# A change to a kernel

A Trainium2 kernel in raw Bass. Each change is traced through the code before it is run; then its result is given, and at the end why.

## The inputs

From the reference program:

~~~python
kernel_name = 'mk_xattn_seq_d1_seqx_r2_3ba68d'
~~~

The reference program's inputs, by name, type and shape:

~~~text
x: float32 [2, 2048, 512]
ctx_1024: float32 [2, 154, 512]
mask_BxS2_ik0: int32 [2, 154]
L0_xattn_ln0_w: float32 [512]
L0_xattn_ln0_b: float32 [512]
L0_xattn_qkv_w: float32 [1536, 512]
L0_xattn_sa_proj_w: float32 [512, 512]
L0_xattn_ln1_w: float32 [512]
L0_xattn_ln1_b: float32 [512]
L0_xattn_q_w: float32 [512, 512]
L0_xattn_k_w: float32 [512, 512]
L0_xattn_v_w: float32 [512, 512]
L0_xattn_ca_proj_w: float32 [512, 512]
L0_xattn_ln2_w: float32 [512]
L0_xattn_ln2_b: float32 [512]
L0_xattn_fc1_w: float32 [2048, 512]
L0_xattn_fc1_b: float32 [2048]
L0_xattn_fc2_w: float32 [512, 2048]
L0_xattn_fc2_b: float32 [512]
~~~

## The kernel

This version passes the check below. Parts that the changes do not touch are left out, as marked.

~~~python
import math
from contextlib import ExitStack
import concourse.bass as bass
from concourse import mybir
P = 128
ALU = mybir.AluOpType
ACT = mybir.ActivationFunctionType
F32 = mybir.dt.float32
F32R = mybir.dt.float32r
I32 = mybir.dt.int32
AX_X = mybir.AxisListType.X
HEAD_DIM = 32
HEADS_PER_GROUP = P // HEAD_DIM
TOK = 512
SUB = TOK // P
EPS = 1e-5
MASK_BIAS = -10000.0
class Memory:
    def __init__(self, nc, stack, phase):
        self.nc, self.stack, self.phase, self.sems = nc, stack, phase, []
# ... lines 21 to 24 left out
    def sbuf(self, name, shape, dtype=F32):
        return self.stack.enter_context(self.nc.sbuf_tensor(f"{self.phase}_{name}", shape, dtype))
    def psum(self, name, shape):
        return self.stack.enter_context(self.nc.psum_tensor(f"{self.phase}_{name}", shape, F32))
    def sem(self, name):
        self.sems.append(self.nc.alloc_semaphore(f"{self.phase}_{name}"))
        return self.sems[-1]
def wait_alone(eng, sem, value, passed):
    eng.wait_ge(sem, value)
    eng.sem_inc(passed, 1)
# ... lines 35 to 39 left out
def make_identity(nc, pool, identity, ident_done):
    nc.gpsimd.memset(identity[:], 0.0).then_inc(ident_done, 1)
    pool.wait_ge(ident_done, 1)
    nc.gpsimd.affine_select(out=identity[:], in_=identity[:], compare_op=ALU.not_equal, fill=1.0, base=0,
                            pattern=[[-1, P]], channel_multiplier=1).then_inc(ident_done, 1)
# ... lines 45 to 66 left out
        identity = m.sbuf("identity", [P, P])
# ... lines 68 to 90 left out
        turned = m.psum("turned", [P, n_turned, TOK])
# ... lines 92 to 96 left out
        ident_done = m.sem("ident_done")
        waits_passed = m.sem("waits_passed")
# ... lines 99 to 435 left out
    second = first = 0
# ... lines 437 to 440 left out
    sum_ready = {}
# ... lines 442 to 463 left out
        start, _, what = min(ready, key=lambda choice: choice[1]) if ready else min(choices)
# ... lines 465 to 489 left out
def attention_phase(nc, name, q_t, k_t, v, out, keys, tiles_per_stage, mask_rows=None):
    tokens = q_t.shape[2]
    batches = k_t.shape[2] // keys
    features = q_t.shape[1]
    groups_per_batch = features // P
    r_tiles = tiles_per_stage
    span = r_tiles * TOK
    stages_per_group = tokens // batches // span
    groups = batches * groups_per_batch
    stages = groups * stages_per_group
    heads = HEADS_PER_GROUP
    scale = 1.0 / math.sqrt(HEAD_DIM)
    masked = mask_rows is not None
    base = 3 * HEAD_DIM
    score_rows = base + (2 if masked else 0)
    exp_rows = score_rows + 2
    long = keys >= TOK
    n_k = -(-keys // P)
# ... lines 508 to 514 left out
        items = [(a, s, k0) for a in range(heads) for s in range(r_tiles * SUB) for k0 in range(0, keys, TOK)]
    else:
        items = [(a, s, 0) for a in range(heads) for s in range(0, r_tiles * SUB, 2)]
    parts = 1 if long else 2
    ring = 3 if long else 2
    n_items = len(items)
    per_head = n_items // heads
    n_reads = n_items + 1
    n_max = heads * r_tiles * SUB
    n_turned = n_max if n_max <= 32 else P
    p_slots = 8 if long else 4
# ... lines 526 to 530 left out
    n_sums = len(sum_ends)
    pool_ops = []
    for n, (a, b) in enumerate(sum_ends):
        pool_ops += [("pair", p) for p in range(a, b + 1)] + [("sum", n)] * (b > a)
    pair_slots = 4
# ... lines 536 to 546 left out
        at = 2 * sum_ends[p][1] + sum_lag
# ... lines 548 to 556 left out
    at = schedule.index(("first", n_parts - 1, 1))
    for _ in range(2):
# ... lines 559 to 564 left out
        at, (what, n, of) = schedule.index(after), job
# ... lines 566 to 573 left out
        last_sum = [job for job in schedule if job[0] == "add_up" and job[1] == (r + 1) * sums_per_tile - 1][0]
        of = last_sum[2]
# ... lines 576 to 583 left out
    tail += [(what, r, 0) for r in range(r_tiles) for what in ("take_weighted", "take_total", "divide")
             if (what, r, -1) in schedule]
# ... lines 586 to 589 left out
        what, number, of = job
# ... lines 591 to 600 left out
            if what == "second" and number == heads * (steps - n_k + tiles[-1]) + heads - 1:
                traffic.append((n, "k", j, of))
            if what == "weigh" and number == steps - n_k + tiles[-1]:
# ... lines 604 to 606 left out
    with ExitStack() as stack:
        m = Memory(nc, stack, name)
        k_move = m.sbuf("k_move", [P, heads, keys], F32R)
        k_hold = m.sbuf("k_hold", [P, heads, keys], F32R)
        q_hold = m.sbuf("q_hold", [P, heads, span], F32R)
        q_move = m.sbuf("q_move", [P, 2, heads, span], F32R)
        v_sb = m.sbuf("v_sb", [P, n_k, P])
        expo = m.sbuf("expo", [P, p_slots, heads, TOK])
        pair_sum = m.sbuf("pair_sum", [P, pair_slots, heads, TOK])
        ones = m.sbuf("ones", [P, HEAD_DIM])
        identity = m.sbuf("identity", [P, P])
        part_max = m.sbuf("part_max", [P, n_max, keys // TOK]) if long else None
        row_max = m.sbuf("row_max", [P, n_turned])
        max_high = m.sbuf("max_high", [n_max, P], F32R)
        max_low = m.sbuf("max_low", [n_max, P], F32R)
        sums = m.sbuf("sums", [P, TOK])
        inverse = m.sbuf("inverse", [P, TOK])
        unscaled = m.sbuf("unscaled", [P, TOK])
        mean = m.sbuf("mean", [P, 2, TOK])
        first = m.psum("first", [P, ring, TOK])
        second = m.psum("second", [P, ring, TOK])
        weighted = m.psum("weighted", [P, n_acc, TOK])
        total = m.psum("total", [P, n_acc, TOK])
        ident_done = m.sem("ident_done")
        first_constants = m.sem("first_constants")
        second_constants = m.sem("second_constants")
        k_move_loaded = [m.sem(f"k_move_loaded{h}") for h in range(len(head_sets))]
        k_hold_loaded = [m.sem(f"k_hold_loaded{j}") for j in range(len(sets))]
        v_loaded = [m.sem(f"v_loaded{j}") for j in range(len(sets))]
        q_hold_loaded = [m.sem(f"q_hold_loaded{h}") for h in range(len(head_sets))]
        q_move_loaded = m.sem("q_move_loaded")
        max_loaded = m.sem("max_loaded")
        first_done = m.sem("first_done")
        first_read = m.sem("first_read")
        row_max_done = m.sem("row_max_done")
        turned = m.sem("turned")
        max_high_done = m.sem("max_high_done")
        second_done = m.sem("second_done")
        exp_done = m.sem("exp_done")
        pool_done = m.sem("pool_done")
        weighted_done = m.sem("weighted_done")
        total_done = m.sem("total_done")
        sums_read = m.sem("sums_read")
        weighted_read = m.sem("weighted_read")
        inverse_done = m.sem("inverse_done")
        mean_done = m.sem("mean_done")
        out_stored = [m.sem(f"out_stored{u}") for u in range(2)]
        waits_passed = m.sem("waits_passed")
        def ge(eng, sem, value, alone=False):
            if isinstance(value, int) and value <= 0:
                return
            if alone and not isinstance(value, int):
                wait_alone(eng, sem, value, waits_passed)
            else:
                eng.wait_ge(sem, value)
        k_count = 16 * (3 + masked)
        n_constants = 2 + masked
        with nc.Block() as block:
            @block.sync
            def _(sp):
                def stacked(dst, src, parts, rows, cols, sem):
                    for j, part in enumerate(parts):
                        sp.dma_start(dst[j * HEAD_DIM:(j + 1) * HEAD_DIM].bitcast(F32),
                                     src[part, rows, cols].rearrange("(a d) t -> d a t", d=HEAD_DIM)).then_inc(sem, 16)
                def group_of(g):
                    return g // groups_per_batch, g % groups_per_batch
                def mask_of(b, n_heads, k0, n):
                    return mask_rows[b, :, k0:k0 + n].unsqueeze(1).to_broadcast([2, n_heads, n])
                def load_k_move(g, h):
                    b, group = group_of(g)
                    a, n = head_sets[h][0], len(head_sets[h])
                    stacked(k_move[:, a:a + n], k_t, (0, 0, 1), bass.ds(group * P + a * HEAD_DIM, n * HEAD_DIM),
                            bass.ds(b * keys, keys), k_move_loaded[h])
                    if masked:
                        sp.dma_start(k_move[base:base + 2, a:a + n].bitcast(F32), mask_of(b, n, 0, keys)).then_inc(
                            k_move_loaded[h], 16)
                def load_k_hold(g, j):
                    b, group = group_of(g)
                    k0, n = sets[j][0] * width, len(sets[j]) * width
                    stacked(k_hold[:, :, k0:k0 + n], k_t, (0, 0, 1), bass.ds(group * P, P),
                            bass.ds(b * keys + k0, n), k_hold_loaded[j])
                    if masked:
                        sp.dma_start(k_hold[base:base + 2, :, k0:k0 + n].bitcast(F32), mask_of(b, heads, k0, n)).then_inc(
                            k_hold_loaded[j], 16)
                def load_v(g, j):
                    b, group = group_of(g)
                    k0, n = sets[j][0], len(sets[j])
                    sp.dma_start(v_sb[0:width, k0:k0 + n],
                                 v[bass.ds(b * keys + k0 * width, n * width), bass.ds(group * P, P)]
                                 .rearrange("(k p) d -> p k d", p=width)).then_inc(v_loaded[j], 16)
                def query_slice(i, r=0, n=span):
                    b, group = group_of(i // stages_per_group)
                    return group, bass.ds(b * (tokens // batches) + (i % stages_per_group) * span + r * TOK, n)
                def load_q_hold(i, h):
                    group, cols = query_slice(i)
                    a, n = head_sets[h][0], len(head_sets[h])
                    stacked(q_hold[:, a:a + n], q_t, (0, 1, 0), bass.ds(group * P + a * HEAD_DIM, n * HEAD_DIM), cols,
                            q_hold_loaded[h])
                def load_q_move(i):
                    group, cols = query_slice(i)
                    stacked(q_move[:, i % 2], q_t, (0, 1, 0), bass.ds(group * P, P), cols, q_move_loaded)
                def load_max(i):
                    ge(sp, first_read, n_reads * (i + 1), alone=True)
                    for row, src in ((score_rows, max_high), (score_rows + 1, max_low)):
                        sp.dma_start(q_move[row:row + 1, i % 2].rearrange("o a (s t) -> o (a s) t", t=P).bitcast(F32),
                                     src[:].bitcast(F32)).then_inc(max_loaded, 16)
                def store_out(i, r):
                    n = i * r_tiles + r
                    ge(sp, mean_done, n + 1, alone=True)
                    group, cols = query_slice(i, r, TOK)
                    sp.dma_start(out[bass.ds(group * P, P), cols], mean[:, r % n_acc]).then_inc(out_stored[r % n_acc], 16)
# ... lines 718 to 805 left out
            def _(pe):
                def first_pass(i, part):
# ... lines 808 to 815 left out
                    if long:
                        mm = nc.tensor.matmul(first[:, n % ring],
# ... lines 818 to 820 left out
                    else:
                        mm = nc.tensor.matmul(first[:, n % ring, half * keys:(half + 1) * keys],
# ... lines 823 to 826 left out
                def turn_max(i):
                    ge(pe, row_max_done, i + 1)
                    nc.tensor.transpose(first[0:n_turned, 0, 0:P], row_max[:], identity[:]).then_inc(turned, 1)
                def second_pass(i, n):
# ... lines 831 to 839 left out
                    held = n - ring if n >= ring else (heads * steps - 1 - n) // ring * ring + n - heads * steps
# ... lines 841 to 844 left out
                def weigh(i, t):
# ... lines 846 to 853 left out
                    for a in range(heads):
                        cols = slice(a * HEAD_DIM, (a + 1) * HEAD_DIM)
                        mm = nc.tensor.matmul(weighted[cols, r % n_acc], v_sb[0:width, k, cols],
                                              expo[0:width, t % p_slots, a], start=k == 0, stop=k == n_k - 1)
                    mm.then_inc(weighted_done, 1)
                def add_up(i, p):
                    r, k = p // sums_per_tile, p % sums_per_tile
                    a, b = sum_ends[p]
                    op = pool_ops.index(("sum", p) if b > a else ("pair", a))
                    slot = a % pair_slots
                    if k == 0:
                        ge(pe, sums_read, i * r_tiles + r - n_acc + 1)
                    ge(pe, pool_done, len(pool_ops) * i + op + 1)
                    for a in range(heads):
                        cols = slice(a * HEAD_DIM, (a + 1) * HEAD_DIM)
                        mm = nc.tensor.matmul(total[cols, r % n_acc], ones[0:width], pair_sum[0:width, slot, a],
                                              start=k == 0, stop=k == sums_per_tile - 1)
                    mm.then_inc(total_done, 1)
# ... lines 872 to 901 left out
            def _(act):
                def exponential(i, n):
                    t, a = n // heads, n % heads
                    if a == 0:
                        ge(act, weighted_done, steps * i + t - p_slots + 1)
                        if t % 2 == 0:
                            last = (t - p_slots) // 2 % (r_tiles * pairs)
                            ge(act, pool_done,
                               len(pool_ops) * (i - (t < p_slots)) + pool_ops.index(("pair", last)) + 1)
                    ge(act, second_done, heads * steps * i + n + 1)
                    nc.scalar.activation(expo[0:width, t % p_slots, a], second[0:width, n % ring], ACT.Exp,
                                         scale=scale).then_inc(exp_done, 1)
                def take_weighted(i, r):
                    n = i * r_tiles + r
                    ge(act, weighted_done, steps * i + n_k * (r + 1))
                    ge(act, mean_done, n)
                    nc.scalar.activation(unscaled[:], weighted[:, r % n_acc], ACT.Copy).then_inc(weighted_read, 1)
# ... lines 919 to 938 left out
            def _(dve):
                if masked:
                    nc.vector.memset(q_hold[base:base + 2].bitcast(F32), 1.0).then_inc(first_constants, 1)
                nc.vector.memset(row_max[:], 0.0).then_inc(first_constants, 1)
                nc.vector.memset(ones[:], 1.0).then_inc(first_constants, 1)
                dve.wait_ge(first_constants, n_constants)
                def maxima(i, n):
                    a, s, k0 = items[n]
                    ge(dve, first_done, n_items * i + n + 1)
                    if long:
# ... lines 949 to 951 left out
                        nc.vector.tensor_reduce(part_max[:, a * r_tiles * SUB + s, k:k + 1], first[:, n % ring],
                                                AX_X, ALU.max).then_inc(first_read, 1)
                    else:
                        if n == 0:
                            ge(dve, turned, i)
                        at = a * r_tiles * SUB + s
                        nc.vector.tensor_reduce(
                            row_max[:, at:at + 2], first[:, n % ring, 0:2 * keys].rearrange("p (s k) -> p s k", k=keys),
                            AX_X, ALU.max).then_inc(first_read if n < n_items - 1 else row_max_done, 1)
                def split_max(i):
                    if long:
                        ge(dve, first_read, n_reads * i + n_items)
                        ge(dve, turned, i)
                        nc.vector.tensor_reduce(row_max[:, 0:n_max], part_max[:], AX_X, ALU.max).then_inc(row_max_done, 1)
                    ge(dve, max_loaded, 32 * i)
                    ge(dve, turned, i + 1)
                    nc.vector.tensor_copy(max_high[:], first[0:n_max, 0, 0:P]).then_inc(max_high_done, 1)
                    ge(dve, max_high_done, i + 1)
                    nc.vector.tensor_tensor(max_low[:], first[0:n_max, 0, 0:P], max_high[:].bitcast(F32),
                                            ALU.subtract).then_inc(first_read, 1 if long else 2)
                def divide(i, r, part):
                    n = i * r_tiles + r
                    if part < 2:
                        ge(dve, sums_read, n + 1)
                        ge(dve, mean_done, n)
                        cols = slice(part * (TOK // 2), (part + 1) * (TOK // 2))
                        nc.vector.reciprocal(inverse[:, cols], sums[:, cols]).then_inc(inverse_done, 1)
                    else:
                        u = r % n_acc
                        ge(dve, inverse_done, 2 * (n + 1))
                        ge(dve, weighted_read, n + 1)
                        ge(dve, out_stored[u], 16 * (i * (r_tiles // n_acc) + r // n_acc))
                        nc.vector.tensor_tensor(mean[:, u], unscaled[:], inverse[:], ALU.mult).then_inc(mean_done, 1)
                def stage(i, with_last, with_next):
                    pending = []
                    for what, n, of in schedule:
                        if of == -1 and not with_last or of == 1 and not with_next:
                            continue
                        if what == "first" and n % parts == parts - 1:
                            maxima(i + 1, n // parts)
                        elif what == "turn":
                            split_max(i + 1)
                        elif what == "divide":
                            pending += [(i + of, n, part) for part in range(3)]
                        if pending and (what == "second" and n % 2 == 1 or not with_next):
                            divide(*pending.pop(0))
                    for job in pending:
                        divide(*job)
                for n in range(n_items):
                    maxima(0, n)
                split_max(0)
                stage(0, False, True)
                with dve.Fori(1, stages - 1) as i:
                    stage(i, True, True)
                stage(stages - 1, True, False)
                for what, n, _ in tail:
# ... lines 1008 to 1013 stand in the diff
    chunks = dim // P
    pieces = next(n for n in range(-(-keys // P), keys) if keys % n == 0)
    piece = keys // pieces
    assert keys <= TOK
    with ExitStack() as stack:
        m = Memory(nc, stack, "context")
        raw = m.sbuf("raw", [P, 2, chunks, dim])
        w_high = m.sbuf("w_high", [P, 2, chunks, dim], F32R)
        w_low = m.sbuf("w_low", [P, 2, chunks, dim], F32R)
        c_raw = m.sbuf("c_raw", [P, chunks, keys])
        c_high = m.sbuf("c_high", [P, chunks, keys], F32R)
        c_low = m.sbuf("c_low", [P, chunks, keys], F32R)
        k_high = m.sbuf("k_high", [P, chunks, keys], F32R)
        k_low = m.sbuf("k_low", [P, chunks, keys], F32R)
        v_sb = m.sbuf("v_sb", [P, pieces, dim])
        mask_raw = m.sbuf("mask_raw", [batches, batch_keys], I32)
        bias = m.sbuf("bias", [batches, batch_keys])
        bias_high = m.sbuf("bias_high", [batches, batch_keys], F32R)
        bias_low = m.sbuf("bias_low", [batches, batch_keys], F32R)
        result = m.psum("result", [P, 4 + pieces, TOK])
# ... lines 1034 to 1043 left out
        with nc.Block() as block:
            @block.sync
            def _(sp):
# ... lines 1047 to 1051 left out
                for part, src in ((0, bias_high), (1, bias_low)):
                    sp.dma_start(mask_rows[:, part], src[:].bitcast(F32)).then_inc(stored, 16)
                for g in range(chunks):
                    sp.wait_ge(result_ready, g + 1)
                    for part, src in ((0, k_high), (1, k_low)):
                        sp.dma_start(k_t[part, g * P:(g + 1) * P, :], src[:, g].bitcast(F32)).then_inc(stored, 16)
                for n in range(pieces):
                    sp.wait_ge(result_ready, chunks + n + 1)
                    sp.dma_start(v[n * piece:(n + 1) * piece, :], v_sb[0:piece, n]).then_inc(stored, 16)
                sp.wait_ge(stored, 16 * (2 + 2 * chunks + pieces))
            @block.scalar
            def _(act):
                act.wait_ge(c_loaded, 16)
                nc.scalar.activation(c_high[:], c_raw[:], ACT.Copy).then_inc(high_done, 1)
                for k in range(2):
                    act.wait_ge(w_loaded[k], 16)
                    nc.scalar.activation(w_high[:, k], raw[:, k], ACT.Copy).then_inc(high_done, 1)
                for g in range(chunks):
                    act.wait_ge(product_done, g + 1)
                    nc.scalar.activation(k_high[:, g], result[:, g, 0:keys], ACT.Copy).then_inc(k_high_done, 1)
            @block.vector
            def _(dve):
                dve.wait_ge(high_done, 1)
                nc.vector.tensor_tensor(c_low[:], c_raw[:], c_high[:].bitcast(F32), ALU.subtract).then_inc(split_done, 1)
                for k in range(2):
                    dve.wait_ge(high_done, k + 2)
                    nc.vector.tensor_tensor(w_low[:, k], raw[:, k], w_high[:, k].bitcast(F32),
                                            ALU.subtract).then_inc(split_done, 1)
                dve.wait_ge(mask_loaded, 16)
                nc.vector.tensor_scalar(bias[:], mask_raw[:], -1.0, 1.0, ALU.mult, ALU.add).then_inc(bias_done, 1)
# ... lines 1082 to 1096 left out
            def _(pe):
                pe.wait_ge(split_done, 2)
                for g in range(chunks):
                    for c in range(chunks):
                        cols = slice(g * P, (g + 1) * P)
                        mm = product(nc, result[:, g, 0:keys], (w_high[:, 0, c, cols], w_low[:, 0, c, cols]),
# ... lines 1103 to 1105 left out
                for n in range(pieces):
                    for c in range(chunks):
                        cols = slice(n * piece, (n + 1) * piece)
                        mm = product(nc, result[0:piece, chunks + n], (c_high[:, c, cols], c_low[:, c, cols]),
                                     (w_high[:, 1, c], w_low[:, 1, c]), c == 0, c == chunks - 1)
                    mm.then_inc(product_done, 1)
def mlp_phase(nc, x_in, xn, w1, b1, w2, b2, out):
# ... lines 1113 to 1119 left out
    ring = 4
    slots = 2
    with ExitStack() as stack:
# ... lines 1123 to 1152 left out
        waits_passed = m.sem("waits_passed")
# ... lines 1154 to 1164 left out
        with nc.Block() as block:
            @block.sync
            def _(sp):
# ... lines 1168 to 1175 left out
                def load_set(k):
# ... lines 1177 to 1179 left out
                    if k % 2 == 0:
                        src = w1.rearrange("(c p) n -> p c n", p=P)[:, :, j * per_set * P:(j + 1) * per_set * P]
                    else:
                        src = w2.rearrange("(k p) n -> p k n", p=P)[:, j * per_set:(j + 1) * per_set]
# ... lines 1184 to 1206 left out
            def _(pe):
                def first_product(t, u, j):
# ... lines 1209 to 1214 left out
                    cols = slice(j % per_set * P, (j % per_set + 1) * P)
                    for c in range(chunks):
                        mm = product(nc, hidden_sum[:, j % ring],
# ... lines 1218 to 1220 left out
                def second_product(t, j):
# ... lines 1222 to 1224 left out
                    for s in range(SUB):
                        if j == 0 and not (isinstance(t, int) and t == 0):
                            pe.wait_ge(out_done, SUB * (t - 1) + s + 1)
                        cols = slice(s * P, (s + 1) * P)
                        mm = product(nc, out_sum[:, s], (h_high[:, j % slots, cols], h_low[:, j % slots, cols]),
# ... lines 1230 to 1243 left out
            def _(act):
# ... lines 1245 to 1250 left out
                def split_high(k):
                    act.wait_ge(w_loaded[k % 2], 16 * (k // 2 + 1))
                    to = w1_high if k % 2 == 0 else w2_high
                    nc.scalar.activation(to[:, k // 2], raw[:, k % 2], ACT.Copy).then_inc(w_high_done, 1)
# ... lines 1255 to 1264 left out
            def _(dve):
                def split_h(t, j):
# ... lines 1267 to 1271 left out
                    nc.vector.tensor_tensor(h_low[:, j % slots], h[:, j % 2], h_high[:, j % slots].bitcast(F32),
                                            ALU.subtract).then_inc(h_ready, 1)
                def add_bias(t, u):
                    dve.wait_ge(x_loaded[u], 16 * (t // 2 + 1))
                    for s in range(SUB):
                        nc.vector.tensor_tensor(x[:, u, s], x[:, u, s], b2_row[:], ALU.add).then_inc(bias_added, 1)
                def finish(t, u):
                    dve.wait_ge(h_used, steps * (t + 1))
                    dve.wait_ge(bias_added, SUB * (t + 1))
                    for s in range(SUB):
                        nc.vector.tensor_tensor(x[:, u, s], out_sum[:, s], x[:, u, s], ALU.add).then_inc(out_done, 1)
# ... lines 1283 to 1291 left out
                def split_low(k):
                    dve.wait_ge(w_high_done, k + 1)
                    high, low = (w1_high, w1_low) if k % 2 == 0 else (w2_high, w2_low)
                    nc.vector.tensor_tensor(low[:, k // 2], raw[:, k % 2], high[:, k // 2].bitcast(F32),
                                            ALU.subtract).then_inc(w_ready, 1)
                split_low(0)
                split_low(1)
                dve.wait_ge(bias_loaded, 32)
                in_pairs(dve, tile)
                finish(tiles - 1, 1)
def transformer_block(nc, x, ctx_t, mask, ln0_w, ln0_b, wq, wk, wv, sa_w, ln1_w, ln1_b, cq_w, ck_w, cv_w, ca_w,
                      ln2_w, ln2_b, fc1_w, fc1_b, fc2_w, fc2_b, out):
    tokens, dim = x.shape
    batches, batch_keys = mask.shape
    def scratch(name, shape):
        return nc.dram_tensor(name, shape, F32, kind="Internal").ap()
    q_t = scratch("q_t", [2, dim, tokens])
    k_t = scratch("k_t", [2, dim, tokens])
    v = scratch("v", [tokens, dim])
    self_t = scratch("self_t", [dim, tokens])
    x1 = scratch("x1", [tokens, dim])
    cq_t = scratch("cq_t", [2, dim, tokens])
    ck_t = scratch("ck_t", [2, dim, batches * batch_keys])
    cv = scratch("cv", [batches * batch_keys, dim])
    mask_rows = scratch("mask_rows", [batches, 2, batch_keys])
    cross_t = scratch("cross_t", [dim, tokens])
# ... lines 1318 to 1324 stand in the diff
    token_phase(nc, "late", x1, ln2_w, ln2_b, attn=cross_t, proj_w=ca_w, x_out=x2, xn_out=xn_t)
    mlp_phase(nc, x2, xn_t, fc1_w, fc1_b, fc2_w, fc2_b, out)
def kernel(**inputs):
    import numpy as np
    import concourse.bacc as bacc
    from concourse.bass_utils import run_bass_kernel_spmd
    def arr(name):
        return np.asarray(inputs[name])
    def turned(a):
        return np.ascontiguousarray(a.T)
    def columns(a):
        return np.ascontiguousarray(a.reshape(-1, P).T)
    x = arr("x")
    batches, length, dim = x.shape
    w = {k: arr(f"L0_xattn_{k}") for k in ("ln0_w", "ln0_b", "qkv_w", "sa_proj_w", "ln1_w", "ln1_b", "q_w", "k_w", "v_w",
                                           "ca_proj_w", "ln2_w", "ln2_b", "fc1_w", "fc1_b", "fc2_w", "fc2_b")}
    arrays = {
        "x": np.ascontiguousarray(x.reshape(batches * length, dim)),
        "ctx_t": turned(arr("ctx_1024").reshape(-1, dim)),
        "mask": np.ascontiguousarray(arr("mask_BxS2_ik0")),
# ... lines 1345 to 1360 left out
~~~

## The check

Each version is built for the chip and then run in the instruction-level simulator with its race detector on. The run must end, and the outputs must be finite and agree with the reference within bounds. A version can fail by a data race, a semaphore race, a deadlock, NaN or inf, wrong values, a read of memory that it has not written, or a refusal by the build. The simulator fills memory that was never written with NaN and refuses most reads of bytes that still belong to an earlier tile. The race detector takes semaphore waits and drains, with what follows from them, as order. Queue order serves between TensorE's matmuls and transposes, except in the row-tile case below; on another engine it does not order a compute instruction's write after an earlier compute instruction's read, whatever the distance. It also counts as data races, when nothing orders them, two engines on one PSUM bank and 32-partition quadrant, reads included; two matmuls from different row tiles of one tiling mode into one bank and quadrant; and two Pool instructions in which different Q7 cores both read or both write the same 16 partitions, the cores being counted from each operand's start partition. A wait on an engine's compute instruction covers its earlier compute instructions. Most reads of SBUF or PSUM bytes last written under another tensor's name are refused, padding included.

## Change 1, to the kernel above

~~~diff
--- before.py
+++ after.py
@@ -1008,6 +1008,409 @@
                     if what == "divide":
                         for part in range(3):
                             divide(stages - 1, n, part)
+def self_phase(nc, name, q_t, k_t, v, out, batches):
+    tokens, features = q_t.shape[2], q_t.shape[1]
+    keys = tokens // batches
+    heads = HEADS_PER_GROUP
+    groups_per_batch = features // P
+    stages_per_group = keys // TOK
+    groups = batches * groups_per_batch
+    stages = groups * stages_per_group
+    scale = 1.0 / math.sqrt(HEAD_DIM)
+    base = 3 * HEAD_DIM
+    exp_rows = base + 2
+    n_k = keys // P
+    n_items = heads * SUB * (keys // TOK)
+    per_head = n_items // heads
+    n_max = heads * SUB
+    n_reads = n_items + 1
+    n_seconds = heads * n_k
+    blocks = n_k // 2
+    per_block = 2 * heads
+    firsts_per_block = n_items // blocks
+    ahead = per_head
+    turn_after = 2
+    ring = 3
+    p_slots = 8
+    pair_slots = 4
+    pieces = 4
+    k_set = n_k // 4
+    pool_ops = [("pair", 0), ("pair", 1), ("pair", 2), ("merge", 1), ("pair", 3), ("pair", 4), ("pair", 5), ("merge", 4),
+                ("pair", 6), ("pair", 7)]
+    summed = [0, 1, 3, 4, 6, 7]
+    sum_ready = [pool_ops.index(("merge", p) if ("merge", p) in pool_ops else ("pair", p)) + 1 for p in summed]
+    n_sums = len(summed)
+    sums_after = {0: [(-1, 4)], 1: [(-1, 5)], 4: [(0, 0), (0, 1)], 5: [(0, 2)], 7: [(0, 3)]}
+    slot_sum = {0: [0, 3], 1: [1], 2: [1, 4], 3: [2, 5]}
+    items = [(a, s, k0) for a in range(heads) for s in range(SUB) for k0 in range(0, keys, TOK)]
+    in_ring = [0, 1] + [(n + turn_after) % ring for n in range(turn_after, n_items)]
+    turn_slot = turn_after % ring
+    read_at = [n if n < turn_after else n + 1 for n in range(n_items)]
+    def reads_needed(slot, at):
+        users = [(read_at[n], in_ring[n]) for n in range(n_items)] + [(turn_after, turn_slot)]
+        last = max((r for r, used in users if used == slot and r < at), default=None)
+        if last is not None:
+            return 0, last + 1
+        return -1, max(r for r, used in users if used == slot) + 1
+    first_of = [[] for _ in range(blocks)]
+    for n in range(n_items):
+        at = n + ahead
+        first_of[n // firsts_per_block].append((1, at) if at < n_items else (2, at - n_items))
+    with ExitStack() as stack:
+        m = Memory(nc, stack, name)
+        k_move = m.sbuf("k_move", [P, heads, keys], F32R)
+        k_hold = m.sbuf("k_hold", [P, heads, keys], F32R)
+        q_hold = m.sbuf("q_hold", [P, heads, TOK], F32R)
+        q_move = m.sbuf("q_move", [P, 2, heads, TOK], F32R)
+        v_sb = m.sbuf("v_sb", [P, n_k, P])
+        expo = m.sbuf("expo", [P, p_slots, heads, TOK])
+        pair_sum = m.sbuf("pair_sum", [P, pair_slots, heads, TOK])
+        ones = m.sbuf("ones", [P, HEAD_DIM])
+        identity = m.sbuf("identity", [P, P])
+        part_max = m.sbuf("part_max", [P, n_max, keys // TOK])
+        row_max = m.sbuf("row_max", [P, n_max])
+        max_high = m.sbuf("max_high", [n_max, P], F32R)
+        max_low = m.sbuf("max_low", [n_max, P], F32R)
+        unscaled = m.sbuf("unscaled", [P, TOK])
+        mean = m.sbuf("mean", [P, TOK])
+        first = m.psum("first", [P, ring, TOK])
+        second = m.psum("second", [P, ring, TOK])
+        weighted = m.psum("weighted", [P, TOK])
+        total = m.psum("total", [P, TOK])
+        ident_done = m.sem("ident_done")
+        ones_done = m.sem("ones_done")
+        rows_set = m.sem("rows_set")
+        k_move_loaded = [m.sem(f"k_move_loaded{a}") for a in range(heads)]
+        k_hold_loaded = [m.sem(f"k_hold_loaded{j}") for j in range(4)]
+        v_loaded = [m.sem(f"v_loaded{j}") for j in range(4)]
+        q_hold_loaded = [m.sem(f"q_hold_loaded{a}") for a in range(heads)]
+        q_move_loaded = m.sem("q_move_loaded")
+        max_loaded = m.sem("max_loaded")
+        first_done = m.sem("first_done")
+        first_read = m.sem("first_read")
+        row_max_done = m.sem("row_max_done")
+        turned = m.sem("turned")
+        max_high_done = m.sem("max_high_done")
+        second_done = m.sem("second_done")
+        exp_done = m.sem("exp_done")
+        pool_done = m.sem("pool_done")
+        weighted_done = m.sem("weighted_done")
+        total_done = m.sem("total_done")
+        weighted_read = m.sem("weighted_read")
+        inverse_done = m.sem("inverse_done")
+        mean_done = m.sem("mean_done")
+        out_stored = m.sem("out_stored")
+        waits_passed = m.sem("waits_passed")
+        def ge(eng, sem, value, alone=False):
+            if isinstance(value, int) and value <= 0:
+                return
+            if alone and not isinstance(value, int):
+                wait_alone(eng, sem, value, waits_passed)
+            else:
+                eng.wait_ge(sem, value)
+        with nc.Block() as block:
+            @block.sync
+            def _(sp):
+                def stacked(dst, src, parts, rows, cols, sem):
+                    for j, part in enumerate(parts):
+                        sp.dma_start(dst[j * HEAD_DIM:(j + 1) * HEAD_DIM].bitcast(F32),
+                                     src[part, rows, cols].rearrange("(a d) t -> d a t", d=HEAD_DIM)).then_inc(sem, 16)
+                def group_of(g):
+                    return g // groups_per_batch, g % groups_per_batch
+                def load_k_move(g, a):
+                    b, group = group_of(g)
+                    stacked(k_move[:, a:a + 1], k_t, (0, 0, 1), bass.ds(group * P + a * HEAD_DIM, HEAD_DIM),
+                            bass.ds(b * keys, keys), k_move_loaded[a])
+                def load_k_hold(g, j):
+                    b, group = group_of(g)
+                    k0, n = j * k_set * P, k_set * P
+                    stacked(k_hold[:, :, k0:k0 + n], k_t, (0, 0, 1), bass.ds(group * P, P), bass.ds(b * keys + k0, n),
+                            k_hold_loaded[j])
+                def load_v(g, j):
+                    b, group = group_of(g)
+                    k0 = j * k_set
+                    sp.dma_start(v_sb[:, k0:k0 + k_set],
+                                 v[bass.ds(b * keys + k0 * P, k_set * P), bass.ds(group * P, P)]
+                                 .rearrange("(k p) d -> p k d", p=P)).then_inc(v_loaded[j], 16)
+                def query_slice(i):
+                    b, group = group_of(i // stages_per_group)
+                    return group, bass.ds(b * keys + (i % stages_per_group) * TOK, TOK)
+                def load_q_hold(i, a):
+                    group, cols = query_slice(i)
+                    stacked(q_hold[:, a:a + 1], q_t, (0, 1, 0), bass.ds(group * P + a * HEAD_DIM, HEAD_DIM), cols,
+                            q_hold_loaded[a])
+                def load_q_move(i):
+                    group, cols = query_slice(i)
+                    stacked(q_move[:, i % 2], q_t, (0, 1, 0), bass.ds(group * P, P), cols, q_move_loaded)
+                def load_max(i):
+                    ge(sp, first_read, n_reads * (i + 1) + turn_after + 1, alone=True)
+                    for row, src in ((base, max_high), (base + 1, max_low)):
+                        sp.dma_start(q_move[row:row + 1, i % 2].rearrange("o a (s t) -> o (a s) t", t=P).bitcast(F32),
+                                     src[:].bitcast(F32)).then_inc(max_loaded, 16)
+                def store_out(i):
+                    ge(sp, mean_done, i + 1, alone=True)
+                    group, cols = query_slice(i)
+                    sp.dma_start(out[bass.ds(group * P, P), cols], mean[:]).then_inc(out_stored, 16)
+                def period(i, g, qt):
+                    number = i if isinstance(i, int) else None
+                    has_next = number is None or number < stages - 1
+                    has_after = number is None or number < stages - 2
+                    new_next = (qt + 1) % stages_per_group == 0 and has_next
+                    new_after = (qt + 2) % stages_per_group == 0 and has_after
+                    after = (i + 2) // stages_per_group if number is not None else g + 1
+                    def heads_free(a):
+                        if has_after:
+                            ge(sp, first_done, n_items * (i + 1) + per_head * (a + 1), alone=True)
+                            load_q_hold(i + 2, a)
+                            if new_after:
+                                load_k_move(after, a)
+                    def k_free(j):
+                        if new_next:
+                            ge(sp, second_done, n_seconds * i + heads * k_set * (j + 1), alone=True)
+                            load_k_hold(g + 1, j)
+                    def v_free(j):
+                        if new_next:
+                            ge(sp, weighted_done, n_k * i + k_set * (j + 1), alone=True)
+                            load_v(g + 1, j)
+                    if has_next:
+                        ge(sp, second_done, n_seconds * i, alone=True)
+                        ge(sp, q_move_loaded, 48 * (i + 1), alone=True)
+                        load_q_move(i + 1)
+                    heads_free(0)
+                    if qt == 0 and number != 0:
+                        ge(sp, weighted_done, n_k * i, alone=True)
+                        load_v(g, 3)
+                    k_free(0)
+                    heads_free(1)
+                    v_free(0)
+                    if number != 0:
+                        store_out(i - 1)
+                    k_free(1)
+                    heads_free(2)
+                    v_free(1)
+                    k_free(2)
+                    heads_free(3)
+                    if has_next:
+                        load_max(i + 1)
+                    v_free(2)
+                    k_free(3)
+                for a in range(heads):
+                    load_q_hold(0, a)
+                    load_k_move(0, a)
+                load_q_move(0)
+                sp.wait_ge(rows_set, 1)
+                for j in range(4):
+                    load_k_hold(0, j)
+                    load_v(0, j)
+                for a in range(heads):
+                    sp.wait_ge(first_done, per_head * (a + 1))
+                    load_q_hold(1, a)
+                sp.wait_ge(rows_set, 3)
+                load_max(0)
+                for qt in range(stages_per_group):
+                    period(qt, 0, qt)
+                with sp.Fori(1, groups - 1) as g:
+                    for qt in range(stages_per_group):
+                        period(g * stages_per_group + qt, g, qt)
+                for qt in range(stages_per_group):
+                    period((groups - 1) * stages_per_group + qt, groups - 1, qt)
+                store_out(stages - 1)
+                sp.wait_ge(out_stored, 16 * stages)
+            @block.gpsimd
+            def _(pool):
+                make_identity(nc, pool, identity, ident_done)
+                pool.wait_ge(ident_done, 2)
+                nc.gpsimd.memset(k_hold[base:base + 2].bitcast(F32), -1.0).then_inc(rows_set, 1)
+                for u in range(2):
+                    pool.wait_ge(rows_set, u + 1)
+                    nc.gpsimd.memset(q_move[base:base + 2, u].bitcast(F32), 0.0).then_inc(rows_set, 1)
+                pool.wait_ge(rows_set, 3)
+                def add_pairs(i):
+                    for at, (what, p) in enumerate(pool_ops):
+                        if what == "pair":
+                            t = 2 * p
+                            ge(pool, exp_done, n_seconds * i + heads * (t + 2))
+                            before = [n for n in slot_sum[p % pair_slots] if summed[n] < p]
+                            if before:
+                                ge(pool, total_done, n_sums * i + before[-1] + 1)
+                            else:
+                                ge(pool, total_done, n_sums * (i - 1) + slot_sum[p % pair_slots][-1] + 1)
+                            nc.gpsimd.tensor_tensor(pair_sum[:, p % pair_slots], expo[:, t % p_slots],
+                                                    expo[:, (t + 1) % p_slots], ALU.add).then_inc(pool_done, 1)
+                        else:
+                            ge(pool, pool_done, len(pool_ops) * i + at)
+                            nc.gpsimd.tensor_tensor(pair_sum[:, p % pair_slots], pair_sum[:, p % pair_slots],
+                                                    pair_sum[:, (p + 1) % pair_slots], ALU.add).then_inc(pool_done, 1)
+                add_pairs(0)
+                with pool.Fori(1, stages) as i:
+                    add_pairs(i)
+            @block.tensor
+            def _(pe):
+                def first_pass(i, n):
+                    a, s, k0 = items[n]
+                    if n % per_head == 0:
+                        ge(pe, q_hold_loaded[a], 48 * (i + 1))
+                        ge(pe, k_move_loaded[a], 48 * (i // stages_per_group + 1))
+                    of, count = reads_needed(in_ring[n], read_at[n])
+                    ge(pe, first_read, n_reads * (i + of) + count)
+                    nc.tensor.matmul(first[:, in_ring[n]], q_hold[0:base, a, s * P:(s + 1) * P],
+                                     k_move[0:base, a, k0:k0 + TOK], start=True, stop=True).then_inc(first_done, 1)
+                def turn_max(i):
+                    of, count = reads_needed(turn_slot, turn_after)
+                    ge(pe, first_read, n_reads * (i + 1 + of) + count)
+                    ge(pe, row_max_done, i + 1)
+                    nc.tensor.transpose(first[0:n_max, turn_slot, 0:P], row_max[:], identity[:]).then_inc(turned, 1)
+                def second_pass(i, n):
+                    t, a = n // heads, n % heads
+                    if a == 0 and t % k_set == 0:
+                        ge(pe, k_hold_loaded[t // k_set], 48 * (i // stages_per_group + 1))
+                    if n == 0:
+                        ge(pe, q_move_loaded, 48 * (i + 1))
+                        ge(pe, max_loaded, 32 * (i + 1))
+                    held = n - ring if n >= ring else (n_seconds - 1 - n) // ring * ring + n - n_seconds
+                    ge(pe, exp_done, n_seconds * i + held + 1)
+                    nc.tensor.matmul(second[:, n % ring], k_hold[0:exp_rows, a, t * P:(t + 1) * P],
+                                     q_move[0:exp_rows, i % 2, a], start=True, stop=True).then_inc(second_done, 1)
+                def weigh(i, t):
+                    if t % k_set == 0:
+                        ge(pe, v_loaded[t // k_set], 16 * (i // stages_per_group + 1))
+                    if t == 0:
+                        ge(pe, weighted_read, i)
+                    ge(pe, exp_done, n_seconds * i + heads * (t + 1))
+                    for a in range(heads):
+                        cols = slice(a * HEAD_DIM, (a + 1) * HEAD_DIM)
+                        mm = nc.tensor.matmul(weighted[cols], v_sb[:, t, cols], expo[:, t % p_slots, a],
+                                              start=t == 0, stop=t == n_k - 1)
+                    mm.then_inc(weighted_done, 1)
+                def add_up(i, n):
+                    if n == 0:
+                        ge(pe, mean_done, i)
+                    ge(pe, pool_done, len(pool_ops) * i + sum_ready[n])
+                    for a in range(heads):
+                        cols = slice(a * HEAD_DIM, (a + 1) * HEAD_DIM)
+                        mm = nc.tensor.matmul(total[cols], ones[:], pair_sum[:, summed[n] % pair_slots, a],
+                                              start=n == 0, stop=n == n_sums - 1)
+                    mm.then_inc(total_done, 1)
+                def batch(i, j, with_last, with_this):
+                    for t in (2 * j - 2, 2 * j - 1):
+                        if t >= 0 and with_this:
+                            weigh(i, t)
+                        if t < 0 and with_last:
+                            weigh(i - 1, t + n_k)
+                    for of, n in sums_after.get(j, ()):
+                        if with_this if of == 0 else with_last:
+                            add_up(i + of, n)
+                def period(i, with_last, with_next, with_after):
+                    for j in range(blocks):
+                        for at in range(per_block):
+                            of, n = first_of[j][at]
+                            if with_next if of == 1 else with_after:
+                                first_pass(i + of, n)
+                            if of == 2 and n == turn_after - 1 and with_next:
+                                turn_max(i + 1)
+                            second_pass(i, j * per_block + at)
+                        batch(i, j, with_last, True)
+                pe.wait_ge(ident_done, 2)
+                pe.wait_ge(ones_done, 1)
+                for n in range(n_items):
+                    first_pass(0, n)
+                for n in range(turn_after):
+                    first_pass(1, n)
+                turn_max(0)
+                for n in range(turn_after, ahead):
+                    first_pass(1, n)
+                pe.wait_ge(rows_set, 3)
+                period(0, False, True, True)
+                with pe.Fori(1, stages - 2) as i:
+                    period(i, True, True, True)
+                period(stages - 2, True, True, False)
+                period(stages - 1, True, False, False)
+                batch(stages, 0, True, False)
+                batch(stages, 1, True, False)
+            @block.scalar
+            def _(act):
+                def exponential(i, n):
+                    t, a = n // heads, n % heads
+                    if a == 0:
+                        ge(act, weighted_done, n_k * i + t - p_slots + 1)
+                        if t % 2 == 0:
+                            p = (t - p_slots) // 2 % blocks
+                            ge(act, pool_done, len(pool_ops) * (i - (t < p_slots)) + pool_ops.index(("pair", p)) + 1)
+                    ge(act, second_done, n_seconds * i + n + 1)
+                    nc.scalar.activation(expo[:, t % p_slots, a], second[:, n % ring], ACT.Exp, scale=scale).then_inc(
+                        exp_done, 1)
+                def take_weighted(i):
+                    ge(act, weighted_done, n_k * (i + 1))
+                    ge(act, mean_done, i)
+                    nc.scalar.activation(unscaled[:], weighted[:], ACT.Copy).then_inc(weighted_read, 1)
+                def period(i, with_last):
+                    for n in range(n_seconds):
+                        exponential(i, n)
+                        if n == per_block + 1 and with_last:
+                            take_weighted(i - 1)
+                period(0, False)
+                with act.Fori(1, stages) as i:
+                    period(i, True)
+                take_weighted(stages - 1)
+            @block.vector
+            def _(dve):
+                nc.vector.memset(ones[:], 1.0).then_inc(ones_done, 1)
+                def maxima(i, n):
+                    a, s, k0 = items[n]
+                    ge(dve, first_done, n_items * i + n + 1)
+                    if n == 0:
+                        ge(dve, row_max_done, i)
+                    k = k0 // TOK
+                    nc.vector.tensor_reduce(part_max[:, a * SUB + s, k:k + 1], first[:, in_ring[n]], AX_X,
+                                            ALU.max).then_inc(first_read, 1)
+                    if n == n_items - 1:
+                        ge(dve, first_read, n_reads * (i + 1))
+                        ge(dve, turned, i)
+                        nc.vector.tensor_reduce(row_max[:], part_max[:], AX_X, ALU.max).then_inc(row_max_done, 1)
+                def split_max(i):
+                    ge(dve, max_loaded, 32 * i)
+                    ge(dve, turned, i + 1)
+                    nc.vector.tensor_copy(max_high[:], first[0:n_max, turn_slot, 0:P]).then_inc(max_high_done, 1)
+                    ge(dve, max_high_done, i + 1)
+                    nc.vector.tensor_tensor(max_low[:], first[0:n_max, turn_slot, 0:P], max_high[:].bitcast(F32),
+                                            ALU.subtract).then_inc(first_read, 1)
+                def invert(i, part):
+                    if part == 0:
+                        ge(dve, total_done, n_sums * (i + 1))
+                    cols = slice(part * (TOK // pieces), (part + 1) * (TOK // pieces))
+                    nc.vector.reciprocal(total[:, cols], total[:, cols]).then_inc(inverse_done, 1)
+                def divide(i):
+                    ge(dve, inverse_done, pieces * (i + 1))
+                    ge(dve, weighted_read, i + 1)
+                    ge(dve, out_stored, 16 * i)
+                    nc.vector.tensor_tensor(mean[:], total[:], unscaled[:], ALU.mult).then_inc(mean_done, 1)
+                def period(i, with_last, with_next, with_after):
+                    for j in range(blocks):
+                        for at in range(per_block):
+                            of, n = first_of[j][at]
+                            if with_next if of == 1 else with_after:
+                                maxima(i + of, n)
+                            if of == 2 and n == turn_after - 1 and with_next:
+                                split_max(i + 1)
+                            if with_last and j == 2 and at % 2 == 1:
+                                invert(i - 1, at // 2)
+                            if with_last and j == 3 and at == 1:
+                                divide(i - 1)
+                for n in range(n_items):
+                    maxima(0, n)
+                for n in range(turn_after):
+                    maxima(1, n)
+                split_max(0)
+                for n in range(turn_after, ahead):
+                    maxima(1, n)
+                period(0, False, True, True)
+                with dve.Fori(1, stages - 2) as i:
+                    period(i, True, True, True)
+                period(stages - 2, True, True, False)
+                period(stages - 1, True, False, False)
+                for part in range(pieces):
+                    invert(stages - 1, part)
+                divide(stages - 1)
 def context_phase(nc, ctx_t, mask, k_w, v_w, k_t, v, mask_rows):
     dim, keys = ctx_t.shape
     batches, batch_keys = mask.shape
@@ -1318,7 +1721,7 @@
     x2 = scratch("x2", [tokens, dim])
     xn_t = scratch("xn_t", [2, dim, tokens])
     token_phase(nc, "qkv", x, ln0_w, ln0_b, v_w=wv, v_out=v, qk=[(wq, q_t), (wk, k_t)])
-    attention_phase(nc, "self", q_t, k_t, v, self_t, tokens // batches, 1)
+    self_phase(nc, "self", q_t, k_t, v, self_t, batches)
     context_phase(nc, ctx_t, mask, ck_w, cv_w, ck_t, cv, mask_rows)
     token_phase(nc, "mid", x, ln1_w, ln1_b, attn=self_t, proj_w=sa_w, x_out=x1, qk=[(cq_w, cq_t)])
     attention_phase(nc, "cross", cq_t, ck_t, cv, cross_t, batch_keys, 4, mask_rows)
~~~

### Trace

1. Hunk by hunk.
 - Hunk 1 adds `self_phase`. Its SBUF tensors are `k_move`, `k_hold`, `q_hold`, `q_move`, `v_sb`, `expo`, `pair_sum`, `ones`, `identity`, `part_max`, `row_max`, `max_high`, `max_low`, `unscaled` and `mean`. Its PSUM tensors are `first`, `second`, `weighted` and `total`. It has its own semaphores and five queues plus Pool work.
 - Hunk 2 replaces the call to `attention_phase(nc, "self", ...)` with `self_phase(nc, "self", q_t, k_t, v, self_t, batches)`.

2. Shapes. `pool_ops` names pairs 0 to 7, and `exponential` looks up `("pair", p)` with `p = ... % blocks`, so `blocks` is 8, `n_k` 16 and `keys` 2048. Then `n_items = 4 * 4 * 4 = 64`, `per_head` 16, `n_max` 16, `n_reads` 65, `n_seconds` 64, `firsts_per_block` 8 and `per_block` 8. `ahead` is 16.

3. Space. Per partition in KiB: `k_move` 32, `k_hold` 32, `q_hold` 8, `q_move` 16, `v_sb` 8, `expo` 64, `pair_sum` 32, `unscaled` and `mean` 4, and under 3 for the rest. The sum is about 199, against the roughly 208 usable that the Trainium skill's page "SBUF — State Buffer" gives. PSUM is 3 + 3 + 1 + 1 = 8 banks, which is all of them. Both fit.

4. The ring of `first`. `in_ring` is `[0, 1]` and then `(n + 2) % 3`: item 2 goes to slot 1, item 3 to 2, item 4 to 0, item 5 to 1, and item 63 to slot 65 % 3 = 2. The turned maxima use slot 2. `read_at` is 0, 1, then n + 1, leaving position 2 of every stage for the read of the turned tile.
 Is slot 1 reused too early by item 2? `reads_needed(1, 3)` finds item 1 at position 1 and returns (0, 2), so the matmul waits for two reads. Item 3 waits for 3, item 4 for 1, item 5 for 4. The slot reuse is guarded.

5. The numbering assumes 65 reads per stage. Who increments `first_read`? There are two places, both on the vector queue: `ALU.max).then_inc(first_read, 1)` in `maxima`, and `ALU.subtract).then_inc(first_read, 1)` in `split_max`. The first memset on that queue is `nc.vector.memset(ones[:], 1.0).then_inc(ones_done, 1)`, which goes to another semaphore. The Pool memsets go to `ident_done` (through `make_identity`) and `rows_set`.

6. First trip on the vector queue. The code runs `for n in range(n_items): maxima(0, n)` and only then `maxima(1, 0)`, `maxima(1, 1)`, `split_max(0)`. Stage 0 has no turned tile at its position 2, since there is no stage before it. After `maxima(0, 2)` the count is 3, after item 62 it is 63, after item 63 it is 64.
 Inside that same call, with n = 63, comes `ge(dve, first_read, n_reads * (i + 1))`, which at i = 0 is a wait for 65.

7. Can anything bring 65? The remaining increments of `first_read` are `maxima(1, 0)` and later ones, all behind this wait on the same queue. The sequencer handles that wait before the following instructions on the queue. No Pool, scalar, tensor or DMA instruction raises the semaphore. `wait_alone` raises `waits_passed`, not `first_read`. A semaphore of this name comes from `m.sem("first_read")`; the Memory lines left out do not show a reason for it to start at 1, and a fresh count of 0 is what the other waits in the phase rely on, for example `ge(pe, first_read, ...)` guarding slot reuse.

8. Question: is the formula perhaps right in later stages, so that only the start is off? Through the items of stage i the reads are 64(i + 1) items plus i turned tiles, that is 65i + 64 = 65(i + 1) − 1. The wait for 65(i + 1) is one too high at every stage. For i = 1 it asks 130 where 129 exist. The last stage has the same gap.
 `load_max` shows the same offset: it asks 65(i + 1) + 3, which is 68 for i = 0, where stage 0, two items and the first split give 67. The waits are consistent with a stage-0 increment for position 2 that no printed instruction makes.

9. Does the tensor queue reach the point before the block? Stage 0 item 63 uses slot 2; the last earlier user is item 60 at position 61, so the wait is for 62, and items 0 to 61 give 62. It is issued, and all 64 items reach the vector engine. `first_pass(1, 0)` waits for 65 · 0 + 63, met at 63. `first_pass(1, 1)` waits for 64, met. `turn_max(0)` asks `first_read` 65 (of = −1, count 65) and `row_max_done` 1. Neither comes, because `row_max` is reduced, and `first_read` raised again, only after the vector wait.
 The scalar queue waits on `second_done`, Pool on `exp_done`, and SP on 68 in `load_max(0)` after `first_done` 16, 32, 48 and 64. Everything stands behind the vector queue.

10. Faults that could come before that. The constant rows: Pool writes `k_hold[96:98]` and `q_move[96:98, u]`, while the loads write partitions 0 to 95 of those tensors, so no bytes are shared. `rows_set` is waited at 1 before the `k_hold` loads and at 3 before `load_max`. `q_hold` for stage 1 is reloaded only after `first_done` reaches 16(a + 1), which covers the matmuls that read head a. The `part_max` columns written in stage 0 are all distinct, since each (a·4 + s, k) appears once. Each closes with the named wait or disjoint range.

11. Operand legality. The matmuls use 96 or 98 rows from partition 0. The column tiles of `weighted` and `total` start at 0, 32, 64 and 96. The in-place `reciprocal` on `total` writes 4-byte words to PSUM, which the Trainium skill's PSUM page allows VectorE. `divide` takes one PSUM input and one SBUF input, within the same page's limit of one PSUM tensor input. No refusal shows.

12. Later hazards are behind the block. `expo` slots wait on both `weighted_done` and the pair's `pool_done`; `total` is rewritten after `mean_done`. They would only matter once stage 0 had finished.

13. Weighing. The vector engine counts 64 reads and waits for 65, with every further increment queued behind its own wait. It does not depend on timing, and no race or refusal is met earlier in the printed lines. The forecast is that the run hangs in the self-attention phase at the first row maximum.

Verdict before the run: it deadlocks (chance of passing: 3 in 100).

### Result

The version deadlocked.

~~~text
DeadlockException: Deadlock detected!
simulate(): machine quiescent with 20 timeline(s) still parked — deadlock:
  core 0 I-2582: parked on SemWait { wait: SyncWait { sync_type: semaphore, id: 122, ant_name: Some("self_first_read"), wait_mode: sem_ge_imm, wait_value: Some(68), wait_reg: None }, receive_overhead_ns: 0 }
  core 0 I-3486: parked on SemWait { wait: SyncWait { sync_type: semaphore, id: 127, ant_name: Some("self_exp_done"), wait_mode: sem_ge_imm, wait_value: Some(8), wait_reg: None }, receive_overhead_ns: 35 }
  core 0 I-3732: parked on SemWait { wait: SyncWait { sync_type: semaphore, id: 122, ant_name: Some("self_first_read"), wait_mode: sem_ge_imm, wait_value: Some(65), wait_reg: None }, receive_overhead_ns: 12 }
  core 0 I-5497: parked on SemWait { wait: SyncWait { sync_type: semaphore, id: 126, ant_name: Some("self_second_done"), wait_mode: sem_ge_imm, wait_value: Some(1), wait_reg: None }, receive_overhead_ns: 8 }
[cut]
~~~

## Trying a fix

Steps 6 to 9 found it: `self_first_read` parks at 65 and 68 (message cut). Stage 0 lacks its position-2 count, so `maxima(0, 1)` must add two; an earlier addition would release slot 1 early. Likewise, the last `load_max` counts two absent items and needs only `65 * stages + 1`.

~~~diff
--- before.py
+++ after.py
@@ -1144,5 +1144,6 @@
                     stacked(q_move[:, i % 2], q_t, (0, 1, 0), bass.ds(group * P, P), cols, q_move_loaded)
                 def load_max(i):
-                    ge(sp, first_read, n_reads * (i + 1) + turn_after + 1, alone=True)
+                    last = isinstance(i, int) and i == stages - 1
+                    ge(sp, first_read, n_reads * (i + 1) + (1 if last else turn_after + 1), alone=True)
                     for row, src in ((base, max_high), (base + 1, max_low)):
                         sp.dma_start(q_move[row:row + 1, i % 2].rearrange("o a (s t) -> o (a s) t", t=P).bitcast(F32),
@@ -1362,6 +1363,7 @@
                         ge(dve, row_max_done, i)
                     k = k0 // TOK
+                    no_turn = isinstance(i, int) and i == 0 and n == turn_after - 1
                     nc.vector.tensor_reduce(part_max[:, a * SUB + s, k:k + 1], first[:, in_ring[n]], AX_X,
-                                            ALU.max).then_inc(first_read, 1)
+                                            ALU.max).then_inc(first_read, 2 if no_turn else 1)
                     if n == n_items - 1:
                         ge(dve, first_read, n_reads * (i + 1))
~~~

Stage 0 now counts 1, 3, 4 and so on to 65, so every position matches `read_at`, and the first split brings 68. Item 2 still waits for the read of item 1. At the end, 65 per stage plus the last split meets the lowered wait. The remaining risk is a race in the later pipeline, which has not yet run; the printed slot and semaphore waits appear to cover it. Chance of passing: 85 in 100.

The patched version deadlocked.

~~~text
DeadlockException: Deadlock detected!
simulate(): machine quiescent with 55 timeline(s) still parked — deadlock:
  core 0 I-2601: parked on SemWait { wait: SyncWait { sync_type: semaphore, id: 121, ant_name: Some("self_first_done"), wait_mode: sem_ge_imm, wait_value: Some(128), wait_reg: None }, receive_overhead_ns: 0 }
  core 0 I-3491: parked on SemWait { wait: SyncWait { sync_type: semaphore, id: 130, ant_name: Some("self_total_done"), wait_mode: sem_ge_imm, wait_value: Some(2), wait_reg: None }, receive_overhead_ns: 35 }
  core 0 I-3493: parked on DeviceAcquire { device: Engine { engine: Pool, component: WAIT_STAGE }, role: OTHER, parts: DeviceParts { mask: 65535, mode: 0 } }
  core 0 I-3495: parked on DeviceAcquire { device: Engine { engine: Pool, component: WAIT_STAGE }, role: OTHER, parts: DeviceParts { mask: 65535, mode: 0 } }
[cut]
~~~

### A second try, on top of the first

The first fault is gone: SP has passed `load_max(0)` and now waits in `heads_free(3)` of period 0 for `self_first_done` 128. A hidden one shows. In the cut message, Pool waits for `self_total_done` 2. For pair 2 of stage 0, `slot_sum[2]` is `[1, 4]` and `summed[1] = 1 < 2`, so `before` is `[1]` and the wait is 2. Sum 1, however, waits for `("merge", 1)`, which adds pair 2 itself. Pair 2 thus waits for its own sum, and PE stops in `add_up(0, 1)` at the end of block 4. The test `summed[n] < p`, also added by the change, must admit only sums of the slot's earlier pair, at most `p - pair_slots`. Pairs 4 to 7 keep sums 0, 1, 1, 2; pair 2 then waits for the previous stage's sum 4.

~~~diff
--- before.py
+++ after.py
@@ -1232,5 +1232,5 @@
                             t = 2 * p
                             ge(pool, exp_done, n_seconds * i + heads * (t + 2))
-                            before = [n for n in slot_sum[p % pair_slots] if summed[n] < p]
+                            before = [n for n in slot_sum[p % pair_slots] if summed[n] <= p - pair_slots]
                             if before:
                                 ge(pool, total_done, n_sums * i + before[-1] + 1)
~~~

Pair 2 starts freely in stage 0 and later waits for sum 4 of the previous stage, the last reader of slot 2, issued after block 0. Merge 1 then completes, sum 1 follows in block 4, and pairs 4 to 7 find their sums. No other pair changes its count. The remaining risk is a data race or a wait in later stages that has not run; recounting the `expo`, `pair_sum` and SP waits shows no further cycle. Chance of passing: 86 in 100.

The patched version passed the check.

The run confirms that all three hunks together end with correct values; the patched version was not run on a chip. The last hunk cures the circular wait without adding order, and it takes back no part of the change. The `load_max` hunk was never tested alone: the first patched run stopped in period 0, far before the last stage. The first try's "must" is too strict: with the second increment on item 2 of stage 0 instead, the count would run 1, 2, 4 and so on to 65, every wait could still be met, and item 3 would only wait for the read of item 2 as well.

## Why change 1 failed

A wait may count only increments that can come before it without its own completion. `attention_phase` was protected because each stage's split follows all its items, so `n_reads * i + n_items` counts none still to come. For the second fault, a buffer's refill must be ordered after the readers of its old contents, and must never wait for a reader of the refill itself. A chip would hang too: the Trainium skill's page "Debugging Trainium Hangs" lists unsatisfiable semaphore waits as a cause.

The trace in hindsight. Steps 6 and 7 decided the first deadlock.

Step 8, "The waits are consistent with a stage-0 increment", is false for `load_max(stages - 1)`: it asks `n_reads * stages + 3`, while all reads of the failing version total `n_reads * stages`, so one more increment would still leave it two short. The patched version lowers that wait as well.

Step 10, "the loads write partitions 0 to 95 of those tensors, so no bytes are shared", is false for `load_max`, which writes rows 96 and 97 of `q_move`; the wait on `rows_set` for 3 orders it.

Step 3, "about 199", recounts to about 198. Step 1's "five queues plus Pool work" counts Pool twice, since Pool is one of the five.

Step 11, "The matmuls use 96 or 98 rows", holds for `first_pass` and `second_pass` only; `weigh` and `add_up` use all 128.

Step 12, "only matter once stage 0 had finished", is false: `expo` slots are reused from t = 8 of stage 0, and the step misses the circular wait of pair 2, which the run of the first try met within stage 0.

Step 7's doubt about a start value of 1 is settled by the first run: from 1, the vector queue's wait would have been met.

To carry over. Where a new event is inserted into a counted sequence, recount every wait on that semaphore for the first stage, a middle one and the last, since an event absent at either end shifts the totals. Where a buffer is refilled, check that the reader its wait names does not itself need the refill.
